# A change to a kernel

A Trainium2 kernel in raw Bass. Each change is traced through the code before it is run; then its result is given, and at the end why.

## The inputs

From the reference program:

~~~python
kernel_name = 'mk_prb_d2_jaxref_r8_45b87c'
~~~

The reference program's inputs, by name, type and shape:

~~~text
L0_attn_x: float32 [16, 512, 128]
L0_attn_Wq: float32 [128, 128]
L0_attn_Wk: float32 [128, 128]
L0_attn_Wv: float32 [128, 128]
L0_attn_Wo: float32 [128, 128]
L0_attn_rel: float32 [16, 129]
L0_attn_ln_gamma: float32 [128]
L0_attn_ln_beta: float32 [128]
L0_ffn_norm1_w: float32 [128]
L0_ffn_norm2_w: float32 [128]
L0_ffn_Wq: float32 [128, 128]
L0_ffn_Wdkv: float32 [64, 128]
L0_ffn_Wuk: float32 [128, 64]
L0_ffn_Wuv: float32 [128, 64]
L0_ffn_Wo: float32 [128, 128]
L0_ffn_ln_g: float32 [64]
L0_ffn_ln_b: float32 [64]
L0_ffn_gate_w: float32 [4, 128]
L0_ffn_gate_b: float32 [4]
L0_ffn_W1: float32 [4, 512, 128]
L0_ffn_b1: float32 [4, 512]
L0_ffn_W2: float32 [4, 128, 512]
L0_ffn_b2: float32 [4, 128]
L1_attn_W1: float32 [256, 128]
L1_attn_b1: float32 [256]
L1_attn_W2: float32 [128, 256]
L1_attn_b2: float32 [128]
L1_attn_Wq: float32 [128, 128]
L1_attn_Wk: float32 [128, 128]
L1_attn_Wv: float32 [128, 128]
L1_attn_Wo: float32 [128, 128]
L1_ffn_gate_w: float32 [32, 128]
L1_ffn_gate_bias: float32 [32]
L1_ffn_w_gate: float32 [32, 64, 128]
L1_ffn_w_up: float32 [32, 64, 128]
L1_ffn_w_down: float32 [32, 128, 64]
L1_ffn_sh_gate: float32 [128, 128]
L1_ffn_sh_up: float32 [128, 128]
L1_ffn_sh_down: float32 [128, 128]
~~~

## The kernel

This version passes the check below. Parts that the changes do not touch are left out, as marked.

~~~python
import concourse.bass as bass
from concourse import mybir
from contextlib import ExitStack
import numpy as np
F32 = mybir.dt.float32
BF16 = mybir.dt.bfloat16
ALU = mybir.AluOpType
ACT = mybir.ActivationFunctionType
AX = mybir.AxisListType
T, D, H, DH = 512, 128, 16, 8
TT = T // 128
HID0, E0 = 2048, 4
E1, TOPK, GROUPS, TOPG = 32, 8, 8, 4
HT = HID0 // 128
MASKED = -1e30
CONSTANTS = [-0.5, 0.5, 1e-5, 1e-6, 1.0, -1.0, 1.0 / D]
RSQ8 = float(1.0 / np.sqrt(8.0))
UNITS = [(0, 0), (1, 0), (1, 1), (0, 1), (2, 0), (2, 1)]
CAUSAL_STEPS = [[(0, 0)], [(1, 0), (3, 384)], [(2, 0)]]
FULL_STEPS = [[(k, 0)] for k in range(4)]
def steps_of(a):
    return FULL_STEPS if a == 2 else CAUSAL_STEPS
def first_query(a, kt):
    return 0 if a == 2 else 128 * kt
def step_width(a, s):
    return sum(T - first_query(a, kt) for kt, _ in steps_of(a)[s])
def max_items(u):
    return [("mx", u, hl, qt) for hl in range(8) for qt in range(TT)]
def exp_items(u):
    s_n = len(steps_of(UNITS[u][0]))
    out = []
    for n in range(2 * s_n):
        out += [("st", u, n // s_n, pair, n % s_n) for pair in range(2)]
        if n >= 2 and (n - 1) % s_n == 0:
            out.append(("fin", u, (n - 2) // s_n))
        if n >= 1:
            out.append(("pv", u, (n - 1) // s_n, (n - 1) % s_n))
    return out + [("pv", u, 1, s_n - 1), ("fin", u, 1)]
def merged(exps, maxes, lead=0, tail=0):
    end = len(exps) - tail
    out, m = list(exps[:lead]), 0
    for n, item in enumerate(exps[lead:end]):
        out.append(item)
        upto = (n + 1) * len(maxes) // (end - lead)
        out += maxes[m:upto]
        m = upto
    return out, list(exps[end:])
def beside(u, maxes, lead, tail):
    out, rest = merged(exp_items(u), maxes, lead, tail)
    return out + [("mrow", u + 1)] + rest
def experts0(lo, hi):
    out = [[("moe0", lo)]] + [[("moe0", n), ("down0", n - 1)] for n in range(lo + 1, hi)]
    return out + [[("down0", hi - 1)]]
def with_experts(exps, first):
    out = sum(experts0(0, first)[:-1], []) + exps[:2] + [("down0", first - 1)]
    chunks = experts0(first, HT // 2)
    for item in exps[2:]:
        out.append(item)
        if item[0] == "pv" and chunks:
            out += chunks.pop(0)
    return out + sum(chunks, [])
def experts1(n, maxes):
    out = [("moe1", n)] + maxes
    if n < HT:
        out.append(("comb", n))
    return out + ([("down1", n - 1)] if n else [])
def spread(items, others, first, every):
    out, rest = [], list(others)
    for n, item in enumerate(items):
        out.append(item)
        if n >= first and (n - first) % every == 0 and rest:
            out.append(rest.pop(0))
    return out + rest
TAIL = 6
MX0, MX3, MX4 = max_items(0), max_items(3), max_items(4)
NORM = [("ln", 0), ("xn", 0)]
PROJECT = [("zT", 0), ("qk0", 0), ("v0", 0), ("latln", 0), ("q1", 0), ("latn", 0), ("q1hi", 0), ("latT", 0),
           ("k1", 0), ("k1hi", 0)]
CHOICE = ([("woT", 1), ("wo", 1)] + MX3[16:24] + [("z2T", 0), ("gate0", 0)] + MX3[24:28] + [("ohT", 0)]
          + MX3[28:] + [("mrow", 3)])
EARLY1, MX4_A_TILE = 5, 3
EXPERTS1 = []
for n in range(HT):
    EXPERTS1 += [NORM[0]] if n == HT - 4 else []
    EXPERTS1 += experts1(n, MX4[max(0, MX4_A_TILE * (n - EARLY1)):max(0, MX4_A_TILE * (n - EARLY1 + 1))])
    EXPERTS1 += [NORM[1]] if n == HT - 1 else []
EXPERTS1 += [("mrow", 4)] + experts1(HT, []) + [("down1", HT), ("y1", 0)]
OPENING = NORM + PROJECT + MX0 + [("mrow", 0)]
LAYER0 = (spread(beside(0, max_items(1), 8, TAIL), [("v1", 0)], 1, 1) + beside(1, max_items(2), 5, TAIL)
          + sum(merged(exp_items(2), MX3[:16], 5), []) + CHOICE
          + with_experts(exp_items(3), 3) + [("y0", 0), ("woT", 0), ("wo", 0)])
LAYER1 = ([("combT", 0)] + EXPERTS1 + spread(beside(4, max_items(5), 0, TAIL), PROJECT, 0, 5)
          + sum(merged(exp_items(5), MX0[:20], 8), []) + [("woT", 2)] + MX0[20:24] + [("wo", 2)] + MX0[24:]
          + [("mrow", 0)])
PROJECTED = ["hT", "hid", "met", "vT", "qk2", "v2"]
SMALLS = ["fin", "mrow", "woT", "wo", "z2T", "gate0", "ohT", "y0", "combT", "y1", "latT"]
def of(kinds, items):
    return [i for i in items if i[0] in kinds]
class Uses:
    def __init__(self, ring, maxima, small, pv, tiles, **others):
        self.ring, self.maxima, self.small, self.pv, self.tiles = (
            {k: n for n, k in enumerate(x)} for x in (ring, maxima, small, pv, tiles))
        self.pv_order = pv
        self.raised = dict(
            ring_full=len(ring), ring_free0=2 * ((len(ring) + 1) // 2), ring_free1=2 * (len(ring) // 2),
            max_full=len(maxima), max_free0=(len(maxima) + 1) // 2, max_free1=len(maxima) // 2,
            small_full=len(small), small_free=len(small), pv_free=len(pv), probs_used=len(tiles), **others)
RINGS = ["zT", "qk0", "v0", "q1", "k1", "v1", "st", "moe0", "moe1"]
BEFORE = Uses(
    of(RINGS, OPENING), of(["mx"], OPENING), of(SMALLS, OPENING), [], [],
    x_in=16, out_done=0, stats=2, rstd=2, xn=1, za=1, zb=1, lat=1, hi=4, parts=4, scr_w=2 * 6 * 16,
    stk0=14 * 16, stk1=0, nmax0=64, nmax1=0, nmax_parts=1, roped=2, acc=0, ssq=0, z2=0, onehot=0, squares=0,
    vrow=0, logm=0, lns=0, metric=0, x0=0, comb=0, comb_hi=0, combS=0, silu=0, dve=3, pool=14)
TURN = Uses(
    of(RINGS, LAYER0) + PROJECTED + of(RINGS, LAYER1),
    of(["mx"], LAYER0) + ["acc0"] + of(["mx", "comb"], LAYER1),
    of(SMALLS, LAYER0) + ["gate1"] + of(SMALLS, LAYER1),
    [("quad", u, g) for u in range(4) for g in range(2)] + ["acc1"] + [("quad", u, g) for u in (4, 5) for g in range(2)],
    of(["st", "moe0", "moe1"], LAYER0 + LAYER1),
    x_in=16, out_done=16, stats=3, rstd=4, xn=2, za=1, zb=1, lat=1, hi=6, parts=6, scr_w=3 * 6 * 16,
    stk0=3 * 14 * 16, stk1=3 * 14 * 16, nmax0=3 * 64, nmax1=3 * 64, nmax_parts=6, roped=2, acc=2, ssq=2, z2=1,
    onehot=1, squares=1, vrow=1, logm=2, lns=1, metric=1, x0=2, comb=1, comb_hi=1, combS=1, silu=HT + 1,
    dve=54, pool=35)
BEFORE.first = dict(stats=0, rstd=0, xn=0, hi=0, parts=0, scr_w=0)
TURN.first = dict(stats=1, rstd=2, xn=1, hi=2, parts=2, scr_w=96)
BEFORE.nth, BEFORE.nth_stack = {0: 1}, {0: 1}
TURN.nth = {1: 1, 2: 2, 3: 3, 4: 4, 5: 5, 0: 6}
TURN.nth_stack = {2: 1, 4: 2, 0: 3, 1: 1, 3: 2, 5: 3}
PRIMED = ("ring_full", "ring_free0", "ring_free1", "max_free0", "max_free1", "small_free", "pv_free",
          "probs_used", "out_done")
def layers_kernel(nc, batches, x, out, w0, w1, w1k, w2, m0_up, m0_down, m0_b2, m0_gate, m1_gate_w,
                  m1_up_w, m1_down_w, m1_shared, m1_router, cols, rows, rel_t, rel_s, mask_t, mask_s,
                  causal_t, causal_s, rope_cos, rope_sin, eye, eye_b, pick0, pick1, ones2, zeros2, before, per):
    counted, counted_before = {}, {}
    scr = nc.dram_tensor("scratch_parts", (3, 2, H, 3, DH, T), BF16, kind="Internal").ap()
    ctx = ExitStack()
    with ctx:
        def sb(name, shape, dt=F32):
            return ctx.enter_context(nc.sbuf_tensor(name, shape, dt))
# ... lines 140 to 142 left out
        W2 = sb("W2", [128, 8, 128])
        up0 = sb("up0", [128, HT, 128])
        down0 = sb("down0", [128, HT, 128])
        b2row = sb("b2row", [128, 128])
        gate0 = sb("gate0", [128, E0])
        gw1 = sb("gw1", [128, HT, 128])
        uw1 = sb("uw1", [128, HT, 128])
        dw1 = sb("dw1", [128, HT, 128])
        shared = sb("shared", [128, 3, 128])
        router = sb("router", [128, E1])
# ... lines 153 to 160 left out
        sel0 = sb("sel0", [128, E0, 128], BF16)
        sel1 = sb("sel1", [128, HT, 128], BF16)
        biasT = sb("biasT", [128, 3, H, 256], BF16)
        biasS = sb("biasS", [128, 2, H, 256], BF16)
# ... lines 165 to 170 left out
        probs = sb("probs", [128, 4, 2, T])
        wk = [sb(f"wk{n}", [128, T]) for n in range(6)]
        h1 = sb("h1", [128, 2, T])
        xt, xn, acc = sb("xt", [128, TT, 128]), sb("xn", [128, TT, 128]), sb("acc", [128, TT, 128])
        za, zb = sb("za", [128, TT, 128]), sb("zb", [128, TT, 128])
        otok, oT, oq = sb("otok", [128, TT, 128]), sb("oT", [128, T]), sb("oq", [128, T])
        x2 = sb("x2", [128, TT, 128])
        ohT = sb("ohT", [128, T])
        penT = sb("penT", [128, T], BF16)
        combS = sb("combS", [128, T], BF16)
# ... lines 181 to 198 left out
        PS = ctx.enter_context(nc.psum_tensor("PS", [128, 8, T], F32))
        PVB, SMB = 4, 7
        SM = PS[:, SMB, :]
        SM_rows = SM.rearrange("p (t c) -> p t c", t=TT)
        PVT = PS[:, PVB, :]
        ACC0 = PS[:, 5 + TURN.maxima["acc0"] % 2, :]
        z2T, hT, vT, hmT, latT = zaT, zaT, zbT, t1, rk
        sem = {n: ctx.enter_context(nc.semaphore(n)) for n in per}
        loads = ctx.enter_context(nc.semaphore("loads"))
        built = ctx.enter_context(nc.semaphore("built"))
        rel_in = ctx.enter_context(nc.semaphore("rel_in"))
        bias = ctx.enter_context(nc.semaphore("bias"))
# ... lines 211 to 218 left out
        LOADS = [(W0, w0), (W1, w1), (W1k, w1k), (W2, w2), (up0, m0_up), (down0, m0_down),
# ... lines 220 to 223 left out
        N_LOADS = 16 * (len(LOADS) + 9)
        def token_outputs(a):
            return zb if a == 0 else otok
        def rows_of(t, n):
            return t[:, n * 128:(n + 1) * 128]
        def at(it, name, n):
            n += name in PRIMED
            return n if it is None else it * per[name] + (before[name] + n)
        def stack_ready(it, now, u):
            name = f"stk{u % 2}"
            return sem[name], at(it, name, now.nth_stack[u] * 14 * 16)
        def nmax_ready(it, n, slot):
            name = f"nmax{slot}"
            return sem[name], at(it, name, 64 * n)
        def unfused(engine):
            n = 0 if engine is nc.vector else 1
            engine.tensor_tensor(spare[:, n:n + 1], const[:, 0, 0:1], const[:, 0, 0:1], ALU.mult)
        def stack_freed(now, u):
            if u == 1 or now is BEFORE:
                return 0
            had = 4 if u == 0 else u - 2
            return now.ring[("st", had, 1, 1, len(steps_of(UNITS[had][0])) - 1)] + 1
        @block.sync
        def _(sp):
# ... lines 248 to 264 left out
            def store_parts(a):
                n = 2 if a == 2 else now.first["parts"] + 2 * a + 2
                sp.wait_ge(sem["parts"], at(it, "parts", n))
                for n, t in enumerate((q3, k3)):
                    for r in range(3):
                        sp.dma_start(scr[a, n, :, r], t[:, r, :]).then_inc(sem["scr_w"], 16)
# ... lines 271 to 274 left out
                sp.wait_ge(sem["ring_full"], at(it, "ring_full", stack_freed(now, u)))
# ... lines 276 to 288 left out
            def load_nmax(u):
                s = u % 2
                sp.wait_ge(sem["small_free"], at(it, "small_free", now.small[("mrow", u)] + 1))
                for g in range(2):
                    for part in range(2):
                        sp.dma_start(qst[64 * g + 48 + part:64 * g + 49 + part, s, g::2],
                                     nmrow[8 * part + g:8 * part + 8:2, :]).then_inc(sem[f"nmax{s}"], 16)
# ... lines 296 to 299 left out
            with sp.Fori(0, batches) as it:
# ... lines 301 to 315 left out
                load_nmax(0)
            sp.wait_ge(sem["nmax0"], before["nmax0"] + batches * per["nmax0"])
            sp.wait_ge(sem["scr_w"], before["scr_w"] + batches * per["scr_w"])
        @block.tensor
        def _(pe):
# ... lines 321 to 324 left out
            def claim_ring(key):
                n = now.ring[key]
                pe.wait_ge(sem[f"ring_free{n % 2}"], at(it, f"ring_free{n % 2}", 2 * (n // 2)))
                return 2 * (n % 2)
            def claim_max(key):
                n = now.maxima[key]
                pe.wait_ge(sem[f"max_free{n % 2}"], at(it, f"max_free{n % 2}", n // 2))
                return 5 + n % 2
            def claim_small(key):
                pe.wait_ge(sem["small_free"], at(it, "small_free", now.small[key]))
            def drained(*keys):
                for slot in range(2):
                    last = max((now.ring[key] for key in keys if now.ring[key] % 2 == slot), default=None)
                    if last is not None:
                        pe.wait_ge(sem[f"ring_free{slot}"], at(it, f"ring_free{slot}", 2 * (last // 2) + 2))
            def transposes(dst, src, n=TT, width=128):
                for t in range(n):
                    mm = nc.tensor.transpose(dst[0:width, t * 128:(t + 1) * 128], src[:, t, :], ident[:])
                return mm
            def by_rows(dst, lhs, rhs, width=128, k=128):
                for t in range(TT):
                    mm = nc.tensor.matmul(dst[:, t * width:(t + 1) * width], rows_of(lhs, t)[0:k], rhs,
                                          start=True, stop=True)
                return mm
# ... lines 349 to 382 left out
                mm.then_inc(sem["ring_full"], 1)
            def values(u, g, s):
                a, hf = UNITS[u]
                v = va if a == 0 else vb
                if s == 0:
                    pe.wait_ge(sem["pv_free"], at(it, "pv_free", now.pv[("quad", u, g)]))
                drained(("st", u, g, 0, s), ("st", u, g, 1, s))
                last = steps_of(a)[-1][-1][0]
# ... lines 391 to 398 left out
                mm.then_inc(sem["probs_used"], 2)
            def attend(items):
                for item in items:
                    kind, u = item[0], item[1]
# ... lines 403 to 407 left out
                        transposes(PS[:, b + 1, :], zb).then_inc(sem["ring_full"], 1)
# ... lines 409 to 414 left out
                            .then_inc(sem["ring_full"], 1)
# ... lines 416 to 418 left out
                        by_rows(PS[:, b, :], zaT, W0[:, 2, :]).then_inc(sem["ring_full"], 1)
# ... lines 420 to 423 left out
                            .then_inc(sem["ring_full"], 1)
# ... lines 425 to 431 left out
                    elif kind == "k1":
                        pe.wait_ge(sem["small_free"], at(it, "small_free", now.small[("latT", 0)] + 1))
                        b = claim_ring(item)
                        nc.tensor.matmul(PS[:, b, :], W1k[:, 0, :], latT[0:64], start=True, stop=True)
                        nc.tensor.matmul(PS[:, b + 1, :], W1k[:, 1, :], latT[0:64], start=True, stop=True)\
                            .then_inc(sem["ring_full"], 1)
                    elif kind == "v1":
                        b = claim_ring(item)
                        by_rows(PS[:, b, :], latT, W1k[:, 2, :], k=64).then_inc(sem["ring_full"], 1)
# ... lines 441 to 452 left out
                    elif kind == "st":
                        if item[2:] == (0, 0, 0):
                            pe.wait_ge(*nmax_ready(it, now.nth_stack[u] if u else 0, u % 2))
                        scores_t(*item[1:])
                    elif kind == "pv":
                        values(*item[1:])
                    elif kind == "fin":
                        pe.wait_ge(sem["pv_free"], at(it, "pv_free", now.pv[("quad", u, item[2])] + 1))
                        claim_small(item)
                        for t in range(TT):
# ... lines 463 to 467 left out
                    elif kind == "wo":
                        claim_small(item)
                        wo = (W0[:, 3, :], W1[:, 320:448], W2[:, 3, :])[u]
                        by_rows(SM, oT, wo).then_inc(sem["small_full"], 1)
                    elif kind == "z2T":
                        claim_small(item)
                        pe.wait_ge(sem["z2"], at(it, "z2", 1))
                        transposes(SM, za).then_inc(sem["small_full"], 1)
                    elif kind == "gate0":
                        claim_small(item)
                        by_rows(SM, z2T, gate0[:], width=E0).then_inc(sem["small_full"], 1)
                    elif kind == "ohT":
                        claim_small(item)
# ... lines 481 to 484 left out
                    elif kind == "moe0":
                        n = item[1]
                        if n == 0:
                            claim_max("acc0")
                            pe.wait_ge(sem["small_free"], at(it, "small_free", now.small[("ohT", 0)] + 1))
                            nc.tensor.matmul(ACC0, b2row[:], ohT[:], start=True, stop=False)\
                                .then_inc(sem["max_full"], 1)
# ... lines 492 to 496 left out
                        mm.then_inc(sem["ring_full"], 1)
# ... lines 498 to 500 left out
                        slot = now.tiles[("moe0", n)] % 4
# ... lines 502 to 505 left out
                    elif kind in ("y0", "y1"):
# ... lines 507 to 509 left out
                        else:
                            pe.wait_ge(sem["pv_free"], at(it, "pv_free", now.pv["acc1"] + 1))
                        claim_small(item)
                        for t in range(TT):
                            mm = nc.tensor.transpose(SM[:, t * 128:(t + 1) * 128], rows_of(t2, t), ident[:])
                        mm.then_inc(sem["small_full"], 1)
                    elif kind == "combT":
                        claim_small(item)
                        pe.wait_ge(sem["comb"], at(it, "comb", 1))
                        for t in range(TT):
                            mm = nc.tensor.transpose(SM[0:E1, t * 128:(t + 1) * 128], lg[:, 3, t, :], ident[:])
                        mm.then_inc(sem["small_full"], 1)
                        pe.wait_ge(sem["combS"], at(it, "combS", 1))
                        pe.wait_ge(sem["pv_free"], at(it, "pv_free", now.pv["acc1"]))
                    elif kind == "moe1":
                        n = item[1]
# ... lines 526 to 528 left out
                        nc.tensor.matmul(PS[:, b + 1, :], uw, hT, start=True, stop=True).then_inc(sem["ring_full"], 1)
# ... lines 530 to 541 left out
                        nc.tensor.matmul(PVT, lhs, probs[:, now.tiles[("moe1", n)] % 4, 0, :], start=(n == 0), stop=(n == HT))\
# ... lines 543 to 549 left out
                transposes(PS[:, b, :], xn).then_inc(sem["ring_full"], 1)
# ... lines 551 to 556 left out
                mm.then_inc(sem["ring_full"], 1)
# ... lines 558 to 561 left out
                mm.then_inc(sem["ring_full"], 1)
                b = claim_ring("vT")
                pe.wait_ge(sem["vrow"], at(it, "vrow", 1))
                transposes(PS[:, b, :], zb).then_inc(sem["ring_full"], 1)
# ... lines 566 to 569 left out
                    .then_inc(sem["ring_full"], 1)
                b = claim_ring("v2")
                by_rows(PS[:, b, :], vT, W2[:, 2, :]).then_inc(sem["ring_full"], 1)
                attend(LAYER1)
        @block.scalar
        def _(act):
# ... lines 576 to 584 left out
            def full(key):
                act.wait_ge(sem["ring_full"], at(it, "ring_full", now.ring[key] + 1))
                return 2 * (now.ring[key] % 2), sem[f"ring_free{now.ring[key] % 2}"]
            def small(key):
                act.wait_ge(sem["small_full"], at(it, "small_full", now.small[key] + 1))
            def by_token(dst, src, scale):
                for t in range(TT):
                    last = act.activation(dst[:, t, :], src[:, t, :], ACT.Copy, scale=scale[:, t:t + 1])
                return last
            def v_columns(v):
                return v[:].rearrange("p t h c -> p (t h) c")[:, :, 0:DH]
            def v_source(b):
                return PS[:, b, :].rearrange("p (n d) -> p n d", d=DH)
            def attend(items):
                for item in items:
                    kind, u = item[0], item[1]
                    if kind == "xn":
                        act.wait_ge(sem["rstd"], at(it, "rstd", now.first["rstd"] + 1))
                        act.wait_ge(sem["xn"], at(it, "xn", now.first["xn"] + 1))
                        by_token(za, xn, st[:, 4, :]).then_inc(sem["za"], 1)
                    elif kind == "zT":
# ... lines 606 to 608 left out
                    elif kind == "qk0":
                        b, _ = full(item)
                        if now is TURN:
                            act.wait_ge(sem["scr_w"], at(it, "scr_w", now.first["scr_w"]))
                        act.activation(q3[:, 0, :], PS[:, b, :], ACT.Copy, scale=RSQ8).then_inc(sem["hi"], 1)
                        act.activation(k3[:, 2, :], PS[:, b + 1, :], ACT.Copy).then_inc(sem["hi"], 1)
                    elif kind == "v0":
                        b, free = full(item)
# ... lines 617 to 619 left out
                    elif kind == "latT":
                        small(item)
                        act.wait_ge(sem["parts"], at(it, "parts", now.first["parts"] + 2))
                        act.activation(latT[0:64], SM[0:64], ACT.Identity, scale=ln_g[0:64], bias=ln_b[0:64])\
                            .then_inc(sem["small_free"], 1)
                    elif kind == "q1hi":
                        act.wait_ge(sem["scr_w"], at(it, "scr_w", now.first["scr_w"] + 96))
                        act.wait_ge(sem["roped"], at(it, "roped", 1))
                        act.activation(q3[:, 0, :], qf, ACT.Copy).then_inc(sem["hi"], 1)
                    elif kind == "k1hi":
                        act.wait_ge(sem["roped"], at(it, "roped", 2))
                        act.activation(k3[:, 2, :], kf, ACT.Copy).then_inc(sem["hi"], 1)
                    elif kind == "v1":
                        b, free = full(item)
                        act.activation(v_columns(vb), v_source(b), ACT.Copy).then_inc(free, 2)
                    elif kind == "mrow":
# ... lines 636 to 641 left out
                        act.activation(nmrow[:], PS[0:16, SMB, :].bitcast(BF16)[:, 0:T], ACT.Copy)\
                            .then_inc(sem["small_free"], 1)
                    elif kind == "st":
                        a = UNITS[u][0]
# ... lines 646 to 648 left out
                        act.activation(probs[:, n % 4, :, 0:w], PS[:, b:b + 2, 0:w], ACT.Exp,
                                       scale=1.0 if a == 0 else RSQ8).then_inc(free, 2)
                    elif kind == "pv" and item[3] == len(steps_of(UNITS[u][0])) - 1:
                        q = now.pv[("quad", u, item[2])]
                        if q >= 1 and now.pv_order[q - 1] != "acc1":
                            act.wait_ge(sem["small_full"], at(it, "small_full", now.small[("fin",) + now.pv_order[q - 1][1:]] + 1))
                        act.wait_ge(sem["probs_used"], at(it, "probs_used", now.tiles[("st", u, item[2], 1, item[3])] + 1))
                        act.activation(oq[:], PVT, ACT.Copy).then_inc(sem["pv_free"], 1)
                    elif kind == "woT":
                        small(item)
                        act.activation(oT[:], SM, ACT.Copy).then_inc(sem["small_free"], 1)
                    elif kind == "wo" and u == 2:
                        act.wait_ge(sem["small_free"], at(it, "small_free", now.small[item] + 1))
                        for t in range(TT):
                            last = act.activation(zb[:, t, 1:], za[:, t, 1:], ACT.Square, accum_out=st[:, 6, t:t + 1])
                        last.then_inc(sem["ssq"], 1)
                    elif kind == "wo" and u == 1:
                        act.wait_ge(sem["small_free"], at(it, "small_free", now.small[item] + 1))
                        for t in range(TT):
                            last = act.activation(za[:, t, :], x2[:, t, :], ACT.Square, accum_out=st[:, 6, t:t + 1])
# ... lines 669 to 671 left out
                    elif kind == "z2T":
                        small(item)
                        act.activation(z2T, SM, ACT.Copy, scale=norm2).then_inc(sem["small_free"], 1)
                    elif kind == "moe0" and item[1] % 2 == 0:
                        n, m = item[1], now.tiles[item]
# ... lines 677 to 681 left out
                    elif kind == "y0":
                        act.wait_ge(sem["probs_used"], at(it, "probs_used", now.tiles[("moe0", HT // 2 - 1)] + 1))
                        act.activation(t2, ACC0, ACT.Copy).then_inc(sem["max_free%d" % (now.maxima["acc0"] % 2)], 1)
                    elif kind == "combT":
# ... lines 686 to 694 left out
                    elif kind == "y1":
                        act.wait_ge(sem["probs_used"], at(it, "probs_used", now.tiles[("moe1", HT)] + 1))
                        act.activation(t2, PVT, ACT.Copy).then_inc(sem["pv_free"], 1)
            attend(OPENING)
            with act.Fori(0, batches) as it:
                now = TURN
                act.wait_ge(sem["acc"], at(it, "acc", 1))
                act.dma_start(xt[:], x[it + 1].rearrange("(t p) c -> p t c", p=128)).then_inc(sem["x_in"], 16)
                attend(LAYER0)
# ... lines 704 to 707 left out
                act.activation(lg[:, 0].rearrange("p t e -> p (t e)"), SM[:, 0:TT * E1], ACT.Exp, scale=-1.0)\
                    .then_inc(sem["small_free"], 1)
                b, free = full("hid")
                for i in range(2):
# ... lines 712 to 719 left out
                act.wait_ge(sem["scr_w"], at(it, "scr_w", 0))
                act.activation(k3[:, 2, :], PS[:, b + 1, :], ACT.Copy).then_inc(sem["hi"], 1)
                act.wait_ge(sem["metric"], at(it, "metric", 1))
                act.activation(q3[:, 0, :], qf, ACT.Copy).then_inc(sem["hi"], 1)
                b, free = full("v2")
                act.activation(v_columns(vb), v_source(b), ACT.Copy).then_inc(free, 2)
                attend(LAYER1)
                act.wait_ge(sem["x0"], at(it, "x0", 2))
                act.dma_start(out[it].rearrange("(t p) c -> p t c", p=128), acc[:]).then_inc(sem["out_done"], 16)
            act.wait_ge(sem["out_done"], batches * 16 + 1)
            act.wait_ge(sem["x_in"], batches * 16 + 16)
        @block.vector
        def _(dve):
# ... lines 733 to 735 left out
            for n, (parts, mask) in enumerate(((biasT, h1[:, 0, 0:256]), (biasS, h1[:, 1, 0:256]))):
# ... lines 737 to 744 left out
                if n == 0:
# ... lines 746 to 748 left out
                    dve.wait_ge(bias, base + H + 5)
                else:
                    dve.tensor_copy(parts[:, 1], tab).then_inc(bias, 1)
                    dve.wait_ge(bias, base + H + 3)
            now, it = BEFORE, None
            def step(instruction):
                count[0] += 1
                instruction.then_inc(sem["dve"], 1)
                dve.wait_ge(sem["dve"], at(it, "dve", count[0]))
            def full(key):
                dve.wait_ge(sem["ring_full"], at(it, "ring_full", now.ring[key] + 1))
                return 2 * (now.ring[key] % 2), sem[f"ring_free{now.ring[key] % 2}"]
            def small(key):
                dve.wait_ge(sem["small_full"], at(it, "small_full", now.small[key] + 1))
            def statistics(src, width=128):
                for t in range(TT):
                    last = dve.bn_stats(bst[:, t, :], src[:, t, 0:width])
                step(last)
                unfused(nc.vector)
                for t in range(TT):
                    last = dve.bn_aggr(mv[:, t, :], bst[:, t, :])
                last.then_inc(sem["stats"], 1)
            def normalise(dst, src, rstd):
                for t in range(TT):
                    last = dve.tensor_scalar(dst[:, t, :], src[:, t, :], mv[:, t, 0:1], rstd[:, t:t + 1],
                                             ALU.subtract, ALU.mult)
                return last
            def attend(items):
                for item in items:
# ... lines 778 to 781 left out
                    elif kind == "xn":
                        dve.wait_ge(sem["rstd"], at(it, "rstd", now.first["rstd"] + 1))
                        normalise(xn, xt, st[:, 0, :]).then_inc(sem["xn"], 1)
                    elif kind == "qk0":
                        b, free = full(item)
                        dve.wait_ge(sem["hi"], at(it, "hi", now.first["hi"] + 1))
                        dve.scalar_tensor_tensor(rq, PS[:, b, :], RSQ8, q3[:, 0, :], ALU.mult, ALU.subtract)\
                            .then_inc(free, 1)
                        dve.wait_ge(sem["hi"], at(it, "hi", now.first["hi"] + 2))
                        dve.tensor_tensor(rk, PS[:, b + 1, :], k3[:, 2, :], ALU.subtract).then_inc(free, 1)
                    elif kind == "latln":
                        r = now.ring[("v0", 0)]
                        dve.wait_ge(sem[f"ring_free{r % 2}"], at(it, f"ring_free{r % 2}", 2 * (r // 2) + 2))
                        statistics(lat, 64)
                    elif kind == "latn":
                        dve.wait_ge(sem["rstd"], at(it, "rstd", now.first["rstd"] + 2))
                        normalise(lat, lat, st[:, 5, :]).then_inc(sem["lat"], 1)
                    elif kind in ("q1", "k1"):
                        b, free = full(item)
                        if kind == "k1":
                            dve.wait_ge(sem["roped"], at(it, "roped", 1))
                        dve.tensor_tensor(t1, PS[:, b, :], cosT[:], ALU.mult).then_inc(free, 1)
                        dve.tensor_tensor(t2, PS[:, b + 1, :], sinT[:], ALU.mult).then_inc(free, 1)
                    elif kind == "mx":
                        _, _, hl, qt = item
                        a, n = UNITS[u][0], now.maxima[item]
                        keys = T if a == 2 else 128 * (qt + 1)
                        dve.wait_ge(sem["max_full"], at(it, "max_full", n + 1))
                        dve.tensor_reduce(nmax[:, u % 2, qt, hl:hl + 1], PS[:, 5 + n % 2, 0:keys], AX.X,
                                          ALU.max, negate=True).then_inc(sem[f"max_free{n % 2}"], 1)
                        if (hl, qt) == (7, TT - 1):
                            dve.wait_ge(sem[f"max_free{n % 2}"], at(it, f"max_free{n % 2}", n // 2 + 1))
                            dve.wait_ge(sem[f"max_free{(n - 1) % 2}"], at(it, f"max_free{(n - 1) % 2}", (n - 1) // 2 + 1))
                            step(dve.tensor_copy(nmp[:, u % 2, :, 0], nmax[:, u % 2]))
                            dve.tensor_tensor(nmp[:, u % 2, :, 1], nmax[:, u % 2], nmp[:, u % 2, :, 0],
                                              ALU.subtract).then_inc(sem["nmax_parts"], 1)
                    elif kind == "fin":
                        small(item)
                        ps = SM.rearrange("p (t j c) -> p t j c", t=TT, j=4)
                        step(dve.reciprocal(rcp[:].unsqueeze(3), ps[:, :, :, DH:DH + 1]))
                        c0 = 64 * UNITS[u][1] + 32 * item[2]
                        dve.tensor_tensor(token_outputs(UNITS[u][0])[:, :, c0:c0 + 32].rearrange("p t (j d) -> p t j d", d=DH),
                                          ps[:, :, :, 0:DH], rcp[:].unsqueeze(3).broadcast_to((128, TT, 4, DH)),
                                          ALU.mult).then_inc(sem["small_free"], 1)
                    elif kind == "wo":
                        small(item)
                        if u == 0:
                            dve.wait_ge(sem["small_free"], at(it, "small_free", now.small[("y0", 0)] + 1))
                            dve.tensor_tensor(acc[:], acc[:], SM_rows, ALU.add).then_inc(sem["small_free"], 1)
                        elif u == 1:
                            dve.tensor_tensor(x2[:], xn[:], SM_rows, ALU.add).then_inc(sem["small_free"], 1)
                        else:
                            step(dve.tensor_scalar(za[:], SM_rows, 0.1, 8.0, ALU.mult, ALU.min))
                            dve.tensor_scalar(za[:], za[:], -8.0, None, ALU.max).then_inc(sem["small_free"], 1)
                    elif kind == "gate0":
                        small(item)
                        lg0 = SM[:, 0:TT * E0].rearrange("p (t e) -> p t e", t=TT)
                        dve.tensor_tensor(g0[:, 0], lg0, gate_b.unsqueeze(1).broadcast_to((128, TT, E0)), ALU.add)\
                            .then_inc(sem["small_free"], 1)
                        dve.wait_ge(sem["small_free"], at(it, "small_free", now.small[item] + 1))
                        step(dve.tensor_reduce(gm[:, 0], g0[:, 0], AX.X, ALU.max))
                        step(dve.tensor_tensor(g0[:, 1], g0[:, 0], gm[:, 0].unsqueeze(2).broadcast_to((128, TT, E0)),
                                               ALU.is_equal))
                        step(dve.tensor_tensor(g0[:, 0], g0[:, 1], tie_w.unsqueeze(1).broadcast_to((128, TT, E0)),
                                               ALU.mult))
                        step(dve.tensor_reduce(gm[:, 1], g0[:, 0], AX.X, ALU.max))
                        dve.tensor_tensor(g0[:, 2], g0[:, 0], gm[:, 1].unsqueeze(2).broadcast_to((128, TT, E0)),
                                          ALU.is_equal).then_inc(sem["onehot"], 1)
                    elif kind == "ohT":
                        small(item)
                        step(dve.tensor_copy(ohT[0:E0], SM[0:E0]))
                        dve.tensor_scalar(penT[0:E0], SM[0:E0], -MASKED, MASKED, ALU.mult, ALU.add)\
                            .then_inc(sem["small_free"], 1)
                    elif kind == "moe0" and item[1] % 2 == 1:
                        n, m = item[1], now.tiles[item]
                        dve.wait_ge(sem["probs_used"], at(it, "probs_used", m - 3))
                        b, free = full(item)
                        for i in range(2):
                            dve.tensor_scalar(probs[:, m % 4, i, :], PS[:, b + i, :], b1e[2 * n + i], 0.0,
                                              ALU.add, ALU.max).then_inc(free, 1)
                    elif kind == "y0":
                        small(item)
                        dve.wait_ge(sem["acc"], at(it, "acc", 2))
                        dve.tensor_tensor(acc[:], acc[:], SM_rows, ALU.add).then_inc(sem["small_free"], 1)
                    elif kind == "combT":
                        dve.wait_ge(sem["comb_hi"], at(it, "comb_hi", 1))
                        dve.tensor_tensor(rq[0:E1], SM[0:E1], combS[0:E1], ALU.subtract).then_inc(sem["small_free"], 1)
                        dve.wait_ge(sem["small_free"], at(it, "small_free", now.small[item] + 1))
                        dve.tensor_copy(combS[32:64], rq[0:E1])
                        step(dve.tensor_copy(penT[0:E1], rq[0:E1]))
                        dve.tensor_tensor(combS[64:96], rq[0:E1], penT[0:E1], ALU.subtract).then_inc(sem["combS"], 1)
                    elif kind == "comb" or item == ("moe1", HT):
                        n = item[1]
                        key = ("moe1", n)
                        m, r, s = now.tiles[key], now.ring[key], (rq, t2)[n % 2]
                        dve.wait_ge(sem["silu"], at(it, "silu", n + 1))
                        b, free = full(key)
                        if n == HT:
                            dve.wait_ge(sem["probs_used"], at(it, "probs_used", m - 3))
                            dve.tensor_tensor(probs[:, m % 4, 0, :], s, PS[:, b + 1, :], ALU.mult).then_inc(free, 2)
                            continue
                        dve.tensor_tensor(s, s, PS[:, b + 1, :], ALU.mult).then_inc(free, 2)
                        dve.wait_ge(sem[f"ring_free{r % 2}"], at(it, f"ring_free{r % 2}", 2 * (r // 2) + 2))
                        c = now.maxima[item]
                        dve.wait_ge(sem["max_full"], at(it, "max_full", c + 1))
                        dve.wait_ge(sem["probs_used"], at(it, "probs_used", m - 3))
                        dve.tensor_tensor(probs[:, m % 4, 0, :], s, PS[:, 5 + c % 2, :], ALU.mult)\
                            .then_inc(sem[f"max_free{c % 2}"], 1)
                    elif kind == "y1":
                        small(item)
                        dve.tensor_tensor(acc[:], acc[:], SM_rows, ALU.add).then_inc(sem["small_free"], 1)
            attend(OPENING)
            counted_before["dve"], count[0] = count[0], 0
            with dve.Fori(0, batches) as it:
                now = TURN
                attend(LAYER0)
                dve.wait_ge(sem["small_free"], at(it, "small_free", now.small[("wo", 0)] + 1))
                statistics(acc)
                dve.wait_ge(sem["rstd"], at(it, "rstd", 2))
                normalise(xn, acc, st[:, 0, :]).then_inc(sem["xn"], 1)
                dve.wait_ge(sem["xn"], at(it, "xn", 1))
                step(dve.tensor_scalar(zb[:], xn[:], 8.0, -8.0, ALU.min, ALU.max))
                for t in range(TT):
                    last = dve.tensor_tensor_reduce(out=x2[:, t, 1:], in0=zb[:, t, 1:], in1=zb[:, t, 1:], scale=1.0,
                                                    scalar=0.0, op0=ALU.mult, op1=ALU.add,
                                                    accum_out=st[:, 8, t:t + 1])
                last.then_inc(sem["squares"], 1)
                dve.wait_ge(sem["small_free"], at(it, "small_free", now.small["gate1"] + 1))
                step(dve.tensor_scalar(lg[:, 0], lg[:, 0], 1.0, None, ALU.add))
                step(dve.reciprocal(lg[:, 0], lg[:, 0]))
                step(dve.tensor_tensor(lg[:, 1], lg[:, 0], gate_bias.unsqueeze(1).broadcast_to((128, TT, E1)),
                                       ALU.add))
                four = lg[:, 1].rearrange("p t (g e) -> p t g e", e=E1 // GROUPS)
                for n, (i, op) in enumerate(((0, ALU.max), (0, ALU.min), (2, ALU.max), (2, ALU.min))):
                    last = dve.tensor_tensor(gs[:, n].unsqueeze(3), four[:, :, :, i:i + 1], four[:, :, :, i + 1:i + 2], op)
                step(last)
                dve.tensor_tensor(gs[:, 4], gs[:, 0], gs[:, 2], ALU.max)
                dve.tensor_tensor(gs[:, 5], gs[:, 0], gs[:, 2], ALU.min)
                step(dve.tensor_tensor(gs[:, 6], gs[:, 1], gs[:, 3], ALU.max))
                step(dve.tensor_tensor(gs[:, 7], gs[:, 5], gs[:, 6], ALU.max))
                step(dve.tensor_tensor(gs[:, 8], gs[:, 4], gs[:, 7], ALU.add))
                mine = gs[:, 8].unsqueeze(3).broadcast_to((128, TT, GROUPS, GROUPS))
                other = gs[:, 8].unsqueeze(2).broadcast_to((128, TT, GROUPS, GROUPS))
                early = earlier.unsqueeze(1).broadcast_to((128, TT, GROUPS, GROUPS))
                dve.tensor_tensor(gg[:, 0], other, mine, ALU.is_gt)
                step(dve.tensor_tensor(gg[:, 1], other, mine, ALU.is_equal))
                step(dve.tensor_tensor(gg[:, 1], gg[:, 1], early, ALU.mult))
                step(dve.tensor_tensor(gg[:, 0], gg[:, 0], gg[:, 1], ALU.add))
                step(dve.tensor_reduce(gs[:, 9], gg[:, 0], AX.X, ALU.add))
                step(dve.tensor_scalar(gs[:, 9], gs[:, 9], float(TOPG), None, ALU.is_lt))
                step(dve.tensor_tensor(lg[:, 2].rearrange("p t (g e) -> p t g e", e=E1 // GROUPS), four,
                                       gs[:, 9].unsqueeze(3).broadcast_to((128, TT, GROUPS, E1 // GROUPS)), ALU.mult))
                unfused(nc.vector)
                for t in range(TT):
                    last = dve.max(top[:, t, :], lg[:, 2, t, :])
                step(last)
# ... lines 938 to 946 left out
                step(dve.tensor_tensor(lg[:, 2], lg[:, 2], gm[:, 1].unsqueeze(2).broadcast_to((128, TT, E1)), ALU.mult))
                dve.tensor_scalar(lg[:, 3], lg[:, 2], 2.5, None, ALU.mult).then_inc(sem["comb"], 1)
                dve.wait_ge(sem["logm"], at(it, "logm", 2))
                step(dve.reciprocal(st[:, 12, :], st[:, 12, :]))
# ... lines 951 to 960 left out
                dve.tensor_tensor(qf, PS[:, b, :], t1, ALU.mult).then_inc(sem["metric"], 1)
                dve.wait_ge(sem["hi"], at(it, "hi", 1))
                dve.tensor_tensor(rk, PS[:, b + 1, :], k3[:, 2, :], ALU.subtract).then_inc(free, 2)
                attend(LAYER1)
                dve.wait_ge(sem["x0"], at(it, "x0", 1))
                dve.tensor_tensor(acc[:, :, 1:], acc[:, :, 1:], za[:, :, 1:], ALU.add)
                dve.tensor_tensor(acc[:, :, 0:1], acc[:, :, 0:1], st[:, 9, :].unsqueeze(2), ALU.add)\
                    .then_inc(sem["x0"], 1)
            counted["dve"] = count[0]
        @block.gpsimd
        def _(pool):
# ... lines 972 to 978 left out
            for t in (va, vb):
                pool.memset(t[:], 0.0)
            pool.memset(ohT[:], 0.0)
            pool.memset(penT[:], 0.0)
            pool.memset(combS[:], 0.0)
# ... lines 984 to 992 left out
            def step(instruction):
                count[0] += 1
                instruction.then_inc(sem["pool"], 1)
                pool.wait_ge(sem["pool"], at(it, "pool", count[0]))
            def with_constant(dst, src, op, c):
                return pool.tensor_tensor(dst, src, const[:, CONSTANTS.index(c), :], op)
            def add(dst, src, c):
                return with_constant(dst, src, ALU.add, c)
            def at_least(dst, src, c):
                unfused(nc.gpsimd)
                return pool.tensor_scalar(dst, src, c, None, ALU.max)
            def power(dst, src, c):
                return with_constant(dst, src, ALU.pow, c)
            def parts(dst, mid, lo, rest):
                unfused(nc.gpsimd)
                step(pool.tensor_copy(dst[:, mid, :], rest))
                pool.tensor_tensor(dst[:, lo, :], rest, dst[:, mid, :], ALU.subtract)\
                    .then_inc(sem["parts"], 1)
            S = [st[:, n, :] for n in range(16)]
            def first_stage():
                pool.wait_ge(sem["stats"], at(it, "stats", now.first["stats"] + 1))
                step(add(S[1], mv[:, :, 1], 1e-5))
                step(power(S[0], S[1], -0.5))
# ... lines 1016 to 1020 left out
                power(S[2], S[2], -0.5).then_inc(sem["rstd"], 1)
                pool.wait_ge(sem["rstd"], at(it, "rstd", now.first["rstd"] + 1))
                pool.wait_ge(sem["xn"], at(it, "xn", now.first["xn"] + 1))
                unfused(nc.gpsimd)
                for t in range(TT):
# ... lines 1026 to 1030 left out
                parts(k3, 1, 0, rk)
                pool.wait_ge(sem["stats"], at(it, "stats", now.first["stats"] + 2))
                step(add(S[5], mv[:, :, 1], 1e-5))
                power(S[5], S[5], -0.5).then_inc(sem["rstd"], 1)
# ... lines 1035 to 1038 left out
                for n, (full, first, p3, mid, lo) in enumerate(((qf, 0, q3, 1, 2), (kf, 2, k3, 1, 0))):
                    pool.wait_ge(sem["hi"], at(it, "hi", now.first["hi"] + 3 + n))
                    step(pool.tensor_tensor(full, full, p3[:, first, :], ALU.subtract))
                    parts(p3, mid, lo, full)
            first_stage()
            counted_before["pool"], count[0] = count[0], 0
            with pool.Fori(0, batches) as it:
                now = TURN
                pool.wait_ge(sem["out_done"], at(it, "out_done", 0))
                pool.wait_ge(sem["xn"], at(it, "xn", 0))
                pool.tensor_tensor(acc[:], xt[:], xn[:], ALU.add).then_inc(sem["acc"], 1)
                pool.wait_ge(sem["ssq"], at(it, "ssq", 1))
                step(with_constant(S[7], S[6], ALU.mult, 1.0 / D))
                step(add(S[7], S[7], 1e-6))
                power(S[7], S[7], -0.5).then_inc(sem["rstd"], 1)
                pool.tensor_tensor(acc[:], acc[:], x2[:], ALU.add).then_inc(sem["acc"], 1)
                pool.wait_ge(sem["stats"], at(it, "stats", 1))
                step(add(S[5], mv[:, :, 1], 1e-5))
# ... lines 1057 to 1077 left out
                parts(k3, 1, 0, rk)
                pool.wait_ge(sem["hi"], at(it, "hi", 2))
                step(pool.tensor_tensor(qf, qf, q3[:, 0, :], ALU.subtract))
                parts(q3, 1, 2, qf)
# ... lines 1082 to 1088 left out
def _host(x):
# ... lines 1090 to 1129 left out
    return dict(
# ... lines 1131 to 1150 left out
        rope_cos=con(np.tile(np.concatenate([cos, cos]), (H, 1))),
        rope_sin=con(np.tile(np.concatenate([-sin, sin]), (H, 1))),
# ... lines 1153 to 1155 left out
def kernel(**inputs):
    from concourse import bacc as _bacc
    from concourse.bass_utils import run_bass_kernel_spmd as _run
    nc = _bacc.Bacc("TRN2", target_bir_lowering=False, num_devices=1)
    arrays = _host(inputs)
    b = arrays["x"].shape[0] - 1
    args = {n: nc.dram_tensor(f"in_{n}", a.shape, mybir.dt.from_np(a.dtype), kind="ExternalInput").ap()
            for n, a in arrays.items()}
    out = nc.dram_tensor("out_0", (b, T, D), F32, kind="ExternalOutput").ap()
    layers_kernel(nc, b, out=out, before=BEFORE.raised, per=TURN.raised, **args)
    r = _run(nc, [{f"in_{n}": a for n, a in arrays.items()}], core_ids=[0])
    return r.results[0]["out_0"]
~~~

## The check

Each version is built for the chip and then run in the instruction-level simulator with its race detector on. The run must end, and the outputs must be finite and agree with the reference within bounds. A version can fail by a data race, a semaphore race, a deadlock, NaN or inf, wrong values, a read of memory that it has not written, or a refusal by the build. The simulator fills memory that was never written with NaN and refuses most reads of bytes that still belong to an earlier tile. The race detector takes semaphore waits and drains, with what follows from them, as order. Queue order serves between TensorE's matmuls and transposes, except in the row-tile case below; on another engine it does not order a compute instruction's write after an earlier compute instruction's read, whatever the distance. It also counts as data races, when nothing orders them, two engines on one PSUM bank and 32-partition quadrant, reads included; two matmuls from different row tiles of one tiling mode into one bank and quadrant; and two Pool instructions in which different Q7 cores both read or both write the same 16 partitions, the cores being counted from each operand's start partition. A wait on an engine's compute instruction covers its earlier compute instructions. Most reads of SBUF or PSUM bytes last written under another tensor's name are refused, padding included.

## Change 1, to the kernel above

~~~diff
--- before.py
+++ after.py
@@ -47,7 +47,7 @@
     return out, list(exps[end:])
 def beside(u, maxes, lead, tail):
     out, rest = merged(exp_items(u), maxes, lead, tail)
-    return out + [("mrow", u + 1)] + rest
+    return out + [("mrow", (u + 1) % 6)] + rest
 def experts0(lo, hi):
     out = [[("moe0", lo)]] + [[("moe0", n), ("down0", n - 1)] for n in range(lo + 1, hi)]
     return out + [[("down0", hi - 1)]]
@@ -60,10 +60,14 @@
             out += chunks.pop(0)
     return out + sum(chunks, [])
 def experts1(n, maxes):
-    out = [("moe1", n)] + maxes
-    if n < HT:
-        out.append(("comb", n))
-    return out + ([("down1", n - 1)] if n else [])
+    out = [("moe1", n)] + maxes[:2] + ([("down1", n - 1)] if n else []) + maxes[2:]
+    return out + ([("comb", n)] if n < HT else [])
+def later(items, *moves):
+    out = list(items)
+    for item, by in moves:
+        n = out.index(item)
+        out.insert(n + by, out.pop(n))
+    return out
 def spread(items, others, first, every):
     out, rest = [], list(others)
     for n, item in enumerate(items):
@@ -76,8 +80,8 @@
 NORM = [("ln", 0), ("xn", 0)]
 PROJECT = [("zT", 0), ("qk0", 0), ("v0", 0), ("latln", 0), ("q1", 0), ("latn", 0), ("q1hi", 0), ("latT", 0),
            ("k1", 0), ("k1hi", 0)]
-CHOICE = ([("woT", 1), ("wo", 1)] + MX3[16:24] + [("z2T", 0), ("gate0", 0)] + MX3[24:28] + [("ohT", 0)]
-          + MX3[28:] + [("mrow", 3)])
+CHOICE = (MX3[16:18] + [("woT", 1)] + MX3[18:20] + [("wo", 1)] + MX3[20:26] + [("z2T", 0)] + MX3[26:28]
+          + [("gate0", 0)] + MX3[28:31] + [("ohT", 0)] + MX3[31:] + [("mrow", 3)])
 EARLY1, MX4_A_TILE = 5, 3
 EXPERTS1 = []
 for n in range(HT):
@@ -87,11 +91,14 @@
 EXPERTS1 += [("mrow", 4)] + experts1(HT, []) + [("down1", HT), ("y1", 0)]
 OPENING = NORM + PROJECT + MX0 + [("mrow", 0)]
 LAYER0 = (spread(beside(0, max_items(1), 8, TAIL), [("v1", 0)], 1, 1) + beside(1, max_items(2), 5, TAIL)
-          + sum(merged(exp_items(2), MX3[:16], 5), []) + CHOICE
-          + with_experts(exp_items(3), 3) + [("y0", 0), ("woT", 0), ("wo", 0)])
+          + sum(merged(exp_items(2), MX3[:16], 5), []) + CHOICE + with_experts(exp_items(3), 3))
+LAST = experts0(0, HT // 2)[-2:]
+LAYER0 = (later(LAYER0, (("mrow", 1), 2), (("fin", 0, 1), 2), (("mrow", 2), 2), (("fin", 1, 1), 2), (("fin", 3, 1), 2),
+                (("mrow", 3), 1))[:-len(sum(LAST, []))]
+          + [("woT", 0)] + LAST[0] + [("wo", 0)] + LAST[1] + [("y0", 0)])
 LAYER1 = ([("combT", 0)] + EXPERTS1 + spread(beside(4, max_items(5), 0, TAIL), PROJECT, 0, 5)
-          + sum(merged(exp_items(5), MX0[:20], 8), []) + [("woT", 2)] + MX0[20:24] + [("wo", 2)] + MX0[24:]
-          + [("mrow", 0)])
+          + beside(5, MX0, 8, TAIL) + [("woT", 2), ("wo", 2)])
+LAYER1 = later(LAYER1, (("mrow", 5), 2), (("fin", 4, 1), 2), (("mrow", 0), 2))
 PROJECTED = ["hT", "hid", "met", "vT", "qk2", "v2"]
 SMALLS = ["fin", "mrow", "woT", "wo", "z2T", "gate0", "ohT", "y0", "combT", "y1", "latT"]
 def of(kinds, items):
@@ -826,7 +833,7 @@
                     elif kind == "wo":
                         small(item)
                         if u == 0:
-                            dve.wait_ge(sem["small_free"], at(it, "small_free", now.small[("y0", 0)] + 1))
+                            dve.wait_ge(sem["acc"], at(it, "acc", 2))
                             dve.tensor_tensor(acc[:], acc[:], SM_rows, ALU.add).then_inc(sem["small_free"], 1)
                         elif u == 1:
                             dve.tensor_tensor(x2[:], xn[:], SM_rows, ALU.add).then_inc(sem["small_free"], 1)
@@ -861,7 +868,7 @@
                                               ALU.add, ALU.max).then_inc(free, 1)
                     elif kind == "y0":
                         small(item)
-                        dve.wait_ge(sem["acc"], at(it, "acc", 2))
+                        dve.wait_ge(sem["small_free"], at(it, "small_free", now.small[("wo", 0)] + 1))
                         dve.tensor_tensor(acc[:], acc[:], SM_rows, ALU.add).then_inc(sem["small_free"], 1)
                     elif kind == "combT":
                         dve.wait_ge(sem["comb_hi"], at(it, "comb_hi", 1))
@@ -895,7 +902,7 @@
             with dve.Fori(0, batches) as it:
                 now = TURN
                 attend(LAYER0)
-                dve.wait_ge(sem["small_free"], at(it, "small_free", now.small[("wo", 0)] + 1))
+                dve.wait_ge(sem["small_free"], at(it, "small_free", now.small[("y0", 0)] + 1))
                 statistics(acc)
                 dve.wait_ge(sem["rstd"], at(it, "rstd", 2))
                 normalise(xn, acc, st[:, 0, :]).then_inc(sem["xn"], 1)
~~~

### Trace

1. The diff, hunk by hunk.
   - `beside` names its mrow `(u + 1) % 6`, so unit 5 can emit `("mrow", 0)`.
   - `experts1` puts `down1` after two maxes and `comb` last. `later` is new and moves an item down a list.
   - `CHOICE` interleaves MX3 with woT, wo, z2T, gate0 and ohT on the small bank SMB = 7.
   - `LAYER0` is edited by `later`, cut by `[:-len(sum(LAST, []))]`, and given a new tail.
   - `LAYER1` uses `beside(5, MX0, 8, TAIL)`, then woT 2 and wo 2, then three moves.
   - In the DVE code, `wo` 0 takes the `acc` wait, `y0` waits for wo 0, and `statistics(acc)` waits for y0.

2. `% 6` in `beside`. For u = 0, 1, 4 the names stay 1, 2, 5; for u = 5 the name becomes `("mrow", 0)`. The tail of 6 in unit 5 is pv(1,1), st, st, pv(1,2), pv(1,3), fin. Moving mrow 0 down two keeps it before fin(5,1), and `Uses` numbers it from the list. `load_nmax(0)` uses that number. This closes.

3. `experts1`. Can `down1` n-1 before `comb` n lock PE against DVE? For n = 0 the list is moe1 0, comb 0. For n = 6 it is moe1 6, two mx, down1 5, one mx, comb 6. For n = 16 it is moe1 16, down1 15. DVE's `comb` 5 stands earlier and needs only moe1 5, its silu and its own max_full. No back edge appears in the printed lines. The inner lines of `down1` are left out.

4. `CHOICE`. MX3 is cut at 16:18, 18:20, 20:26, 26:28, 28:31 and 31:, which covers 16 to 31 once. mrow 3 follows the last mx. Moving it down by 1 puts it behind `("moe0", 0)`. That item waits for ohT's small_free, and ohT is earlier in the list. mrow 3 still precedes unit 3's first st. This closes.

5. `LAYER0` tail: which three items does the cut remove? Unit 3 is `(0, 1)`, so s_n = 3 and `exp_items(3)` has 12 st, 6 pv and 2 fin. `with_experts(..., 3)` builds `experts0(3, 8)`: [moe0 3], [moe0 4, down0 3], [5, 4], [6, 5], [7, 6], [down0 7], six chunks. The loop over `exps[2:]` meets six pv and pops one chunk at each, so none is left for the final `sum(chunks, [])`. The list ends with st(3,1,0,2), st(3,1,1,2), pv(3,1,1), moe0 7, down0 6, pv(3,1,2), down0 7, fin(3,1).

6. `later` on `("fin", 3, 1)` by 2: it is already last, so the insert past the end leaves it last. `LAST` is [[moe0 7, down0 6], [down0 7]], and `sum(LAST, [])` has length 3. The cut therefore drops pv(3,1,2), down0 7 and fin(3,1), not moe0 7, down0 6 and down0 7. The appended tail is woT 0, moe0 7, down0 6, wo 0, down0 7, y0. moe0 7 and down0 6 now occur twice. pv(3,1,2) and fin(3,1) no longer occur.

7. Does anything restore the lost pv? The pv list in `TURN` is fixed and still names `("quad", 3, 1)` as index 7 and `"acc1"` as index 8. For a quad, ACT raises `pv_free` only in the branch `item[3] == len(steps_of(...)) - 1`, which for that quad was pv(3,1,2). PE at `combT` waits `pv_free` for `now.pv["acc1"]` = 8 frees above the primed one. Only quads 0 to 6 give one, seven in all. The eighth would have to come from later ACT items, which depend on PE passing combT.

8. The probs tiles show an earlier stop. Let m be `now.tiles[("moe0", 7)]`; the dict keeps the second occurrence. The entries before it are moe0 6 = m-4, the two st of (3,1,2) = m-3 and m-2, and the first moe0 7 = m-1. `probs_used` counts consumption. After the first down0 6 it stands at m-3 above the primed value, because the two st tiles have no pv. The second down0 6 makes m-2, and down0 7 makes m-1. ACT's `y0` waits for `now.tiles[("moe0", HT // 2 - 1)] + 1` = m+1. Two increments are missing.

9. Could PE go on and supply them? PE's y0 transposes t2, which ACT's y0 writes; its wait lines are partly left out. Even if PE passed y0, it meets combT and the wait of step 7 before any further pv or down1. ACT is held at y0, so `pv_free` cannot move. The stop holds either way in the first turn.

10. Does the duplicate give a race before that? moe0 7 has ring indices k and k+1, and the dict gives k+1 to both. The first claims that slot, which the last st(3,1,1,2) at k-1 has freed, and raises ring_full to k+1. DVE wants k+2, so it reads after the second moe0 7 has rewritten the same banks. DVE's `m - 3` wait on `probs_used` is met by the first down0 6. It then writes `probs[:, m % 4]`, which is moe0 6's slot, since m-4 and m share it. The second down0 6 may read that slot at the same time. Lines 498 to 500, where down0 waits, are left out, so this race is possible rather than shown.

11. Does the build object? Dropping fin(3,1) removes one DVE `step`, making 53 against `dve=54`. `counted["dve"]` stores the count, but no printed line compares it. Whether a left-out line does, or looks up `("fin", 3, 1)` in `now.small`, cannot be told.

12. DVE waits. wo 0 waits `acc` ≥ 2 before changing acc, y0 then waits for wo 0's small_free, and `statistics(acc)` waits for y0. wo 0 precedes y0 in the new tail, so this chain is consistent.

13. Remaining `LAYER1` moves. mrow 5 and fin(4,1) move down two, and mrow 5 still precedes unit 5's first st. woT 2 and wo 2 follow the last fin. Nothing new here.

14. Weighing: the cut at the end of `LAYER0` removes a pv and a fin instead of expert items. ACT at y0 waits for `probs_used` that no instruction will raise, and PE at combT waits for `pv_free` likewise. That stop is certain from the printed lines. The race of step 10 and a build-time count check are possible but rest on unseen lines. The forecast is a hang in the first turn.

Verdict before the run: it deadlocks (chance of passing: 4 in 100).

### Result

The version failed with a data race.

~~~text
RaceCondition: Single-core race (core 0)
WRITE(probs) without proper synchronization with prior op READ(probs) which is PE instruction #978, but this WRITE is only synchronized with PE instructions through #977.
Prior Instruction I-1942 :  PE Matmult wait:S[ring_free1]>=R[PE_tmp_1847] out=[dt.float32@PS_set+2560:[[4096, 128], [1, 512]]] in=[dt.float32@probs_set:[[4096, 128], [1, 512]], dt.float32@down0_set+1536:[[2048, 128], [1, 128]]] start_tensor_calc=False stop_tensor_calc=False tile_size=(128, 128) tile_position=(0, 0) 
Current Instruction I-4733 : DVE TensorScalarPtr wait:S[ring_full]>=R[DVE_tmp_4730] out=[dt.float32@probs_set:[[4096, 128], [1, 512]]] in=[dt.float32@PS_set+1024:[[4096, 128], [1, 512]], dt.float32@col_set+41:[[43, 128], [1, 1]], 0] op0=AluOpType.add reverse0=False op1=AluOpType.max reverse1=False apply_transpose=False is_tensor_scalar_addr=False is_scalar_tensor_tensor=False is_tensor_tensor_scan=False negate_second_output=False  update:S[ring_free1]++1
Prior Instruction Traceback:
  File 
~~~

## Trying a fix

Step 10 found it. Offset `down0_set+1536` is row 12 of `down0`, so read #978 fits the second `("down0", 6)`; the DVE write is `("moe0", 7)`, fed from bank 2. A repair must emit each item once and keep `pv(3,1,2)`, `fin(3,1)` and the probs consumption order.

~~~diff
--- before.py
+++ after.py
@@ -93,8 +93,8 @@
 LAYER0 = (spread(beside(0, max_items(1), 8, TAIL), [("v1", 0)], 1, 1) + beside(1, max_items(2), 5, TAIL)
           + sum(merged(exp_items(2), MX3[:16], 5), []) + CHOICE + with_experts(exp_items(3), 3))
-LAST = experts0(0, HT // 2)[-2:]
+LAST = experts0(0, HT // 2)[-1]
 LAYER0 = (later(LAYER0, (("mrow", 1), 2), (("fin", 0, 1), 2), (("mrow", 2), 2), (("fin", 1, 1), 2), (("fin", 3, 1), 2),
-                (("mrow", 3), 1))[:-len(sum(LAST, []))]
-          + [("woT", 0)] + LAST[0] + [("wo", 0)] + LAST[1] + [("y0", 0)])
+                (("mrow", 3), 1)))
+LAYER0 = [item for item in LAYER0 if item not in LAST] + [("woT", 0)] + LAST + [("wo", 0), ("y0", 0)]
 LAYER1 = ([("combT", 0)] + EXPERTS1 + spread(beside(4, max_items(5), 0, TAIL), PROJECT, 0, 5)
           + beside(5, MX0, 8, TAIL) + [("woT", 2), ("wo", 2)])
~~~

Only `("down0", 7)` is moved, by name, between woT 0 and wo 0. `("down0", 6)` stays before `pv(3,1,2)`, since moving both would consume the st tiles before moe0 6 and hold the `oq` copy. Consumption matches `tiles`, all eight quads free their bank, and DVE counts 54 steps again. The reordered `LAYER1` has not yet been reached, and left-out waits there could expose a second fault. Chance of passing: 77 in 100.

The patched version passed the check.

The pass bears out that emitting `("moe0", 7)` and `("down0", 6)` once each cures the race (`("down0", 7)` occurred only once in the failing list too); it was not run on a chip. Given up are `("moe0", 7)` and `("down0", 6)` between woT 0 and wo 0, and any item between wo 0 and y0. The entry `(("fin", 3, 1), 2)` still moves nothing, because that item is last in its list, and could go. The hunks in `CHOICE` and `LAYER1` were checked only together.

## Why change 1 failed

The rule is the message's: a write must be ordered after the earlier read of its slot. Before the change each probs tile had one writer and one consuming item, so DVE's `m - 3` count on `probs_used` covered every read of the slot that it reused. A chip is exposed to it too: the Trainium skill's architecture overview calls unsynchronised access to the same memory a real hazard.

The trace in hindsight. Steps 5 and 6 found the wrong cut and the duplicates, and step 10 found this very pair, but called it "possible rather than shown". Step 14 then ranked the hang first. The printed waits settle how far DVE's write is held: `m - 3` is met by the first down0 6, and `full(item)` reaches only as far as the second moe0 7, behind which the second down0 6 is queued. Only a wait in the left-out lines of down0 that held the read until after DVE's write could have ordered the pair, and the message shows that the read's wait on `ring_free1` does not. Step 3 says that `comb` 5 "needs only" three things, but the printed code of `comb` also waits for `probs_used`, a count that down1 1, earlier in the list, should bring.

The detector needs no unlucky schedule, and the stalls at ACT's `y0` and PE's combT come later in the lists and cannot hold this write back. The hang of steps 7 and 8 follows from the printed counts, but no run reached it. The patched version keeps pv(3,1,2) and fin(3,1) and has neither missing increment.

To carry over. When a schedule list is cut by a count and items are appended again, write out its real tail; for an item left in twice, check that the waits looked up by key also cover the second instance's reads, and rank an unordered pair ahead of a stall that comes later in the lists.
